# A change to a kernel

A Trainium2 kernel in raw Bass. Each change is traced through the code before it is run; then its result is given, and at the end why.

## The inputs

From the reference program:

~~~python
kernel_name = 'mk_adj_preln_d4_adj_256_09f4ef'
~~~

The reference program's inputs, by name, type and shape:

~~~text
x: float32 [2708, 256]
adj: float32 [2708, 2708]
L0_gnn_Wm: float32 [256, 256]
L0_gnn_al: float32 [64]
L0_gnn_ar: float32 [64]
L1_gnn_gat_W: float32 [3, 256, 256]
L1_gnn_gat_a: float32 [3, 512, 1]
L1_gnn_edge_Wih: float32 [768, 256]
L1_gnn_edge_Whh: float32 [768, 256]
L1_gnn_edge_bih: float32 [768]
L1_gnn_edge_bhh: float32 [768]
L1_gnn_node_Wih: float32 [768, 256]
L1_gnn_node_Whh: float32 [768, 256]
L1_gnn_node_bih: float32 [768]
L1_gnn_node_bhh: float32 [768]
L2_gnn_W: float32 [256, 512]
L3_gnn_W: float32 [256, 256]
L3_gnn_B: float32 [256]
~~~

## The kernel

This version passes the check below. Parts that the changes do not touch are left out, as marked.

~~~python
from contextlib import ExitStack
import numpy as np
import concourse.bass as bass
from concourse import mybir
F32 = mybir.dt.float32
F16 = mybir.dt.float16
BF16 = mybir.dt.bfloat16
FP8 = mybir.dt.float8e4
ALU = mybir.AluOpType
ACT = mybir.ActivationFunctionType
AX = mybir.AxisListType
RMAX = bass.bass_isa.ReduceOp.max
P = 128
def gnn_stack_kernel(nc, t_in, out):
    N, D = t_in["x"].shape[0], 256
    NREAL = out.shape[0]
    NT = N // P
    DC = D // P
    H0, F0 = 4, 64
    C0 = F0 + 1
    H1 = 3
# ... lines 22 to 25 left out
    G0 = [(0, 8), (8, 7), (15, 7)]
    GA = [(0, 6), (6, 8), (14, 8)]
# ... lines 28 to 41 left out
    WSCALE = 1024.0
    AGG_BANK = [0, 1, 3, 2]
    NORM_LAG = 3
    NRING = 6
# ... lines 46 to 53 stand in the diff
    W2SCALE = 32.0
    SUP = [(2 * s, 2 * s + 2) for s in range(NT // 2)]
# ... lines 56 to 58 left out
    QUARTER = NT * P // 2
    CHECK_L2 = 18
    assert N == NT * P and DC == 2
    with ExitStack() as ctx:
        def sb(name, shape, dt=F32):
            return ctx.enter_context(nc.sbuf_tensor(name, shape, dt))
        sems = {}
        def sem(name):
            if name not in sems:
                sems[name] = ctx.enter_context(nc.semaphore(name))
            return sems[name]
        AT = sb("AT", [P, NT, N], FP8)
        X = sb("X", [P, NT, D])
        ident = sb("ident", [P, P])
# ... lines 73 to 75 left out
        junk = scratch[:].bitcast(BF16)
        check_junk = scratch[:, 256:256 + QUARTER // 4].bitcast(FP8)
        mv = sb("mv", [P, NT, 2])
        ln = sb("ln", [P, 6, NT])
# ... lines 80 to 82 left out
        AR = 30054
        arena = sb("arena", [P, AR])
        PS = ctx.enter_context(nc.psum_tensor("PS", [P, 8, 512], F32))
        class Arena:
            def __init__(self):
                self.at = 0
            def take(self, *dims, dt=F32, size=4):
                n = int(np.prod(dims))
                words = -(-n * size // 4)
                words += words % 2
                v = arena[:, self.at:self.at + words]
                self.at += words
                assert self.at <= AR, (self.at, AR)
                if dt != F32:
                    v = v.bitcast(dt)
                v = v[:, 0:n]
                if len(dims) == 2:
                    v = v.rearrange("p (a b) -> p a b", a=dims[0])
                if len(dims) == 3:
                    v = v.rearrange("p (a b c) -> p a b c", a=dims[0], b=dims[1])
                if len(dims) == 4:
                    v = v.rearrange("p (a b c d) -> p a b c d", a=dims[0], b=dims[1], c=dims[2])
                return v
# ... lines 106 to 110 left out
        stg_at = a0.at
        STG = a0.take(4, 1024)
        stg_end = a0.at
# ... lines 114 to 117 left out
        a0w.at = e_at
# ... lines 119 to 122 left out
        a0.at = a0w.at
# ... lines 124 to 133 left out
        a0s = Arena()
        a0s.at = mask_at
        RAW = a0s.take(4, 3 * D)
        HALF = a0s.take(4, 2, 3 * D, dt=F16, size=2)
        assert a0s.at <= stg_at
# ... lines 139 to 144 stand in the diff
        HHL = a1.take(NT, 2, D, dt=F16, size=2)
# ... lines 146 to 154 stand in the diff
        WHHS = a1.take(DC, 2, 3 * D, dt=F16, size=2)
        assert a1.at <= stg_end
        gws_at = a1.at
        GWS = a1.take(DC, 2, 3 * D, dt=F16, size=2)
        late_at = a1.at
        ah = Arena()
        ah.at = late_at
# ... lines 162 to 171 left out
        tmp.at = rows_at
# ... lines 173 to 180 left out
        a2.at = rows_end
        MB1 = a2.take(1024)
        MB = [MB0, MB1]
        PW = a2.take(NRING, 1024, dt=BF16, size=2)
        assert a2.at <= gws_at
        a2.at = gws_at
        Y = a2.take(NRING, 1024, dt=mybir.dt.uint8, size=1)
# ... lines 188 to 190 left out
        a2.at = late_at
        EB2 = a2.take(N)
        a2.at = late_at
# ... lines 194 to 199 left out
        tmp.at = rows_at
# ... lines 201 to 207 left out
        a3.at = rows_end
# ... lines 209 to 215 left out
        a3.at = rows_at
# ... lines 217 to 220 left out
        a3.at = es_at
# ... lines 222 to 232 left out
        DN = sb("DN", [P, NT])
        NOTI = sb("NOTI", [P, P])
        identh = sb("identh", [P, P], F16)
        RDEG = sb("RDEG", [P, NT])
# ... lines 237 to 254 stand in the diff
        HW_D = nc.dram_tensor("hw_saved", [H1, P, NT, 2 * (D + 2)], F16, kind="Internal").ap()
        EL_D = nc.dram_tensor("el_rows", [NT, H0, P], F32, kind="Internal").ap()
        block = ctx.enter_context(nc.Block())
        adjT = t_in["adjT"].rearrange("(j p) i -> j p i", p=P)
        units0 = [(g, h) for g in range(len(GA)) for h in range(H0)]
        chunk0 = [(g, j) for g in range(len(GA)) for j in range(NT)]
        chunk3 = [(g, j) for g in range(len(G0)) for j in range(NT)]
        banks_before = []
        cnt = 0
        for g, h in units0:
            banks_before.append(cnt)
            cnt += GA[g][1]
        banks_before.append(cnt)
        stg_before = [16 * len(range(q, len(chunk0), 4)) for q in range(4)]
# ... lines 269 to 275 stand in the diff
                on_act = threshold_on_act(n, j)
                act_thr.append(act_thr[-1] + on_act)
# ... lines 278 to 295 left out
            return AGG_BANK[t % 4]
        pieces = ([("gatW", 0, c, WSCALE) for c in range(DC)] + [("edge_WihT", 1, c, WSCALE / AV) for c in range(DC)]
# ... lines 298 to 336 stand in the diff
            return eng.value_load(sens_any[0:1, 0:1], min_val=0, max_val=1)
        def link_on(eng, name):
            s = sem(name)
            state = [0]
            def link(ins):
                state[0] += 1
                ins.then_inc(s, 1)
                eng.wait_ge(s, state[0])
            return link
        @block.sync
        def _(sp):
# ... lines 348 to 350 left out
            def load_chunk(n):
                g, j = chunk0[n]
                b0, nb = GA[g]
                if 4 <= n < NT + 4:
                    sp.wait_ge(sem("stg_cast"), n - 3)
                if n >= NT + 4:
                    sp.wait_ge(sem("stg_used"), n - 3 - NT)
                sp.dma_start(STG[:, n % 4, 0:nb * P], adjT[j, :, b0 * P:(b0 + nb) * P]
                             ).then_inc(sem(f"stg{n % 4}"), 16)
            def load_el(n):
                g, h = units0[n]
                b0, nb = GA[g]
# ... lines 363 to 366 left out
                sp.dma_start(ELB[:, n % 2, 0:nb * P].rearrange("p (k q) -> p k q", q=P),
                             EL_D[b0:b0 + nb, h, :].partition_broadcast(P)).then_inc(sem(f"elb{n % 2}"), 16)
            def load_piece(raw, piece, name):
                which, k, c, _ = piece
                if which == "gatW":
                    sp.dma_start(raw.rearrange("p (h n) -> p h n", h=H1),
                                 t_in["gatW"][:, c * P:(c + 1) * P, :].rearrange("h p n -> p h n")).then_inc(sem(name), 16)
                elif which == "W2T":
                    for q in range(2):
                        row = (1 - q) * D + c * P
                        sp.dma_start(raw[:, q * D:(q + 1) * D], t_in["W2T"][row:row + P, :]).then_inc(sem(name), 16)
                else:
                    sp.dma_start(raw, t_in[which][c * P:(c + 1) * P, :]).then_inc(sem(name), 16)
            def save_piece(half, piece, name):
                which, k, c, _ = piece
                sp.dma_start(WS_D[k, :, c, :, :], half).then_inc(sem(name), 16)
# ... lines 383 to 386 left out
            sp.dma_start(A1[:], t_in["gat_a"]).then_inc(sem("w1"), 16)
            sp.dma_start(DN[:], t_in["diag"]).then_inc(sem("dn"), 16)
            sp.dma_start(GWT.rearrange("p (h c) d -> p h c d", h=H1),
                         t_in["gatWT"].rearrange("h (c p) k -> p h c k", p=P)).then_inc(sem("w1"), 16)
            for n in range(4, NT):
                load_chunk(n)
                i, odd = divmod(n - 5, 2)
                if odd == 1 and 0 <= i < len(pieces):
                    sp.wait_ge(sem("ws"), i + 1)
                    save_piece(HALF[:, i % 4, :, :], pieces[i], f"ws_out{i % 4}")
                    if i + 4 < len(pieces):
                        load_piece(RAW[:, i % 4, :], pieces[i + 4], f"raw{i % 4}")
            sp.wait_ge(sem("el_t"), 1)
            sp.dma_start(EL_D.rearrange("t h q -> (t h) q"), ELT[0:NT * H0, :]).then_inc(sem("el_rows"), 16)
            sp.wait_ge(sem("el_rows"), 16)
            load_el(0)
# ... lines 403 to 419 stand in the diff
                sp.dma_start(raw[0:3, 0:3 * D], t_in[ih].partition_broadcast(3)).then_inc(sem(name), 16)
                sp.dma_start(raw[0:3, 3 * D:4 * D], t_in[hh][2 * D:3 * D].partition_broadcast(3)).then_inc(sem(name), 16)
                sp.dma_start(rawb[0:3, :], t_in[hh][0:2 * D].partition_broadcast(3)).then_inc(sem(name), 16)
# ... lines 423 to 433 stand in the diff
            for t in range(NT):
                sp.wait_ge(sem("h1"), t + 1)
# ... lines 436 to 442 stand in the diff
            sp.dma_start(HT_D, HTS).then_inc(sem("ht_saved"), 16)
            sp.wait_ge(sem("et"), 1)
# ... lines 445 to 451 stand in the diff
                if t >= 4:
                    sp.wait_ge(sem("gru_x"), base + t - 3)
                sp.dma_start(to[:, t % 4, :], H_D[:, t, :]).then_inc(sem(f"hr{t % 4}"), 16)
# ... lines 455 to 469 stand in the diff
            load_h(0, HR, 0)
            load_h(1, HR, 0)
# ... lines 472 to 484 stand in the diff
                             ).then_inc(sem(f"hwst{t % 2}"), 16)
                if t == NT - 2:
                    sp.wait_ge(sem("ns_lo"), DC * len(SUP))
                    sp.wait_ge(sem("nb_mm"), 1)
                    sp.wait_ge(sem("ht_saved"), 16)
                    for i in range(2):
# ... lines 491 to 497 stand in the diff
            load_products(0, 3)
            sp.wait_ge(sem("nb_mm"), NT)
            load_maxima(1)
            sp.wait_ge(sem("gru_x"), NT)
            load_scores(EB2, 2)
# ... lines 503 to 527 stand in the diff
                    i = piece_at[m + 4]
                    sp.wait_ge(sem("ws"), len(pieces) + i)
                    load_piece(RAW2, pieces2[i], "raw0")
                old = m - 6
                n, j = divmod(old, NT)
                if old >= 0 and n % 3 == 2 and n < 8:
                    for c, (t0, t1) in enumerate(HWPART):
# ... lines 535 to 537 left out
                if m == 182:
                    sp.wait_ge(sem("ws"), len(pieces) + len(pieces2))
                    sp.wait_ge(sem("bias_n"), 1)
                    sp.wait_ge(sem("checked"), CHECK_ATT)
# ... lines 542 to 550 left out
                    sp.wait_ge(sem("checked"), i - 3)
                load_check(i, CK[:, q % 4, :], f"ck{q % 4}")
            def write_out(done, before):
                for g, (b0, nb) in enumerate(G0):
                    sp.wait_ge(sem(done), before + b0 + nb)
                    last = b0 + nb == NT
                    full = nb - 1 if last else nb
                    sp.dma_start(out[b0 * P:(b0 + full) * P, :].rearrange("(t p) d -> p t d", p=P),
                                 X[:, b0:b0 + full, :]).then_inc(sem("out"), 16)
# ... lines 560 to 563 left out
            with sp.If(layer3_needed(sp) == 1):
# ... lines 565 to 567 left out
                for m, (g, j) in enumerate(chunk3):
                    b0, nb = G0[g]
# ... lines 570 to 577 left out
        def _(pool):
# ... lines 579 to 586 left out
            pool.memset(ET[:], 1.0).then_inc(sem("consts"), 1)
# ... lines 588 to 593 left out
            pool.tensor_scalar(NOTI[:], ident[:], -1.0, 1.0, ALU.mult, ALU.add).then_inc(sem("consts"), 1)
            pool.tensor_copy(identh[:], ident[:]).then_inc(sem("consts"), 1)
            for t in range(NT):
                pool.wait_ge(sem(f"stg{t % 4}"), 16 * (t // 4 + 1))
                pool.tensor_copy(AT[:, t, 0:GA[0][1] * P], STG[:, t % 4, 0:GA[0][1] * P], saturate=False
                                 ).then_inc(sem("stg_cast"), 1)
                if t % 2 == 1 and t // 2 < len(pieces):
                    i = t // 2
                    pool.wait_ge(sem(f"raw{i % 4}"), 16 * (i // 4 + 1))
                    if i >= 4:
                        pool.wait_ge(sem(f"ws_out{i % 4}"), 16 * (i // 4))
                    split(RAW[:, i % 4, :], HALF[:, i % 4, :, :], pieces[i][3], 3 * D)
            pool.wait_ge(sem("coef"), 1)
            for t in range(NT):
                if t >= 3:
                    pool.wait_ge(sem("mov"), t - 2)
                pool.wait_ge(sem("htf"), t + 1)
                pool.tensor_tensor(TS[:, t % 3, :].rearrange("p (h b c) -> p h b c", h=H0, b=2)[:, :, 1, :],
# ... lines 612 to 617 stand in the diff
                pool.tensor_tensor(blk, blk, NOTI[:], ALU.mult, saturate=False).then_inc(sem("diag0"), 1)
# ... lines 619 to 622 left out
            for t in range(NT):
                pool.wait_ge(sem("h1"), t + 1)
# ... lines 625 to 629 left out
            def apply(t, base, hr):
# ... lines 631 to 670 stand in the diff
            for t in range(NT + 1):
# ... lines 672 to 677 left out
            with pool.If(layer3_needed(pool) == 1):
                m = 0
                for g, (b0, nb) in enumerate(G0):
                    for j in range(NT):
                        pool.wait_ge(sem("t_b"), NT + m + 1)
                        v = RCP[:, m % 2, 0:nb * P]
                        pool.tensor_tensor(v, v, DIST[:, m % 4, 0:nb * P], ALU.add).then_inc(sem("t_d"), 1)
# ... lines 685 to 688 left out
        def _(act):
            act.dma_start(WM[:, :, 0:D], t_in["Wm"].rearrange("(c p) n -> p c n", p=P)).then_inc(sem("w0"), 16)
            act.dma_start(WMT, t_in["WmT"].rearrange("(c p) n -> p c n", p=P)).then_inc(sem("w0"), 16)
            act.wait_ge(sem("consts"), 1)
            for h in range(H0):
                for q, name in enumerate(("al", "ar")):
                    act.dma_start(ALR[F0 * (h % 2):F0 * (h % 2) + F0, h // 2, q * H0 + h:q * H0 + h + 1],
                                  t_in[name].unsqueeze(1)).then_inc(sem("w0"), 16)
            def norm_sqrt(q, part=0):
                t0, t1 = norm_parts[q][part]
                count = parts_before(q) + part + 1
                act.wait_ge(sem("var"), count)
                act.activation(ln[:, 1, t0:t1], ln[:, 0, t0:t1], ACT.Sqrt).then_inc(sem("sqrt"), 1)
            def norm_ready(q, part=0):
                act.wait_ge(sem("rstd"), parts_before(q) + part + 1)
            def norm_block(q, t, full, high=None):
                act.activation(full, X[:, t, :], ACT.Relu, bias=ln[:, 5, t:t + 1],
                               scale=ln[:, 2, t:t + 1]).then_inc(sem(f"h{q}" if q < 3 else "h"), 1)
                if high is not None:
                    act.activation(high, X[:, t, :], ACT.Relu, bias=ln[:, 5, t:t + 1],
                                   scale=ln[:, 2, t:t + 1]).then_inc(sem(f"hi{q}"), 1)
            def norm(t):
# ... lines 711 to 714 left out
                act.activation(HS[:, t % 2, :], X[:, t, :], ACT.Relu, bias=ln[:, 5, t:t + 1],
                               scale=ln[:, 2, t:t + 1]).then_inc(sem("h"), 1)
# ... lines 717 to 719 left out
            for t in range(NT):
# ... lines 721 to 727 left out
                act.activation(HT0[:, t % 2, :], PS[:, t % 2, 0:D], ACT.Copy).then_inc(sem("hT"), 1)
# ... lines 729 to 731 left out
            for t in range(NT):
                act.wait_ge(sem("t_b"), t + 1)
# ... lines 734 to 745 stand in the diff
                m = n * NT + j
                if m >= NTHR:
                    act.wait_ge(sem("m_plus"), m - NTHR + 1)
                act.activation(THR[:, m % NTHR, 0:nb * P], ELB[:, n % 2, 0:nb * P], ACT.Sigmoid,
                               bias=ERB[:, j, h:h + 1], scale=SHARP, saturate=False).then_inc(sem("t_act"), 1)
            def evict(n):
                g, h = units0[n]
                b0, nb = GA[g]
                if n >= 1:
                    act.wait_ge(sem("x_l0"), n)
                for k in range(nb):
                    act.wait_ge(sem("bank_full"), banks_before[n] + k + 1)
                    for q in range(2):
                        act.activation(E[:, k, q * C0:(q + 1) * C0], PS[:, k, q * C0:(q + 1) * C0], ACT.Copy,
                                       scale=COEF[:, q, (b0 + k) * H0 + h:(b0 + k) * H0 + h + 1]
                                       ).then_inc(sem("bank_free"), 1)
            act.wait_ge(sem("mov"), NT)
            act.wait_ge(sem("u_mm"), 1)
# ... lines 764 to 771 stand in the diff
                        threshold(n, j)
# ... lines 773 to 775 left out
            for t in range(NT + 2):
# ... lines 777 to 788 left out
                if u >= 0 and u % 2 == 1:
                    act.wait_ge(sem("tr1"), u + 1)
                    act.activation(HTS[:, u, :], PS[:, 6 + u % 2, 0:D].bitcast(F16), ACT.Copy).then_inc(sem("hts_act"), 1)
            act.wait_ge(sem("fr_arg"), 1)
            act.activation(FR, FR, ACT.Exp).then_inc(sem("fr"), 1)
            def support_high(s, c):
# ... lines 795 to 797 left out
                act.activation(NSH[:, s % 2, c, 0, :], PS[:, c, 0:D], ACT.Copy).then_inc(sem("ns_hi"), 1)
# ... lines 799 to 818 left out
                    act.wait_ge(sem("p_ready"), m - NRING + 1)
                act.activation(Y[:, m % NRING, 0:nb * P], MB[n % 2][:, 0:nb * P], ACT.Relu,
                               bias=E1B[:, j * H1 + h:j * H1 + h + 1], saturate=False).then_inc(sem("y_act"), 1)
# ... lines 822 to 827 left out
                               ).then_inc(sem("p_ready"), 1)
# ... lines 829 to 863 left out
            act.wait_ge(sem("es_done"), NT * H1)
# ... lines 865 to 904 left out
                        act.activation(v, v, ACT.Square, bias=small[:, 17:18]).then_inc(sem("mov"), 1)
                        act.wait_ge(sem("mov"), NT + m + 1)
# ... lines 907 to 911 left out
        def _(dve):
# ... lines 913 to 921 left out
            def norm_scales(q, part=0):
                t0, t1 = norm_parts[q][part]
                count = parts_before(q) + part + 1
# ... lines 925 to 984 left out
                                  MOV[:, t, :, 0, :], ALU.subtract).then_inc(sem("mov"), 1)
            for t in range(NT):
                if t >= 3:
                    dve.wait_ge(sem("mov"), t - 2)
# ... lines 989 to 1006 left out
            def adj_words(m):
                b0, nb = GA[units0[m // NT][0]]
# ... lines 1009 to 1034 left out
            def head_out(n):
                g, h = units0[n]
                b0, nb = GA[g]
# ... lines 1038 to 1140 left out
            dve.tensor_scalar(small[0:H1, 28:28 + H1], ident[0:H1, 0:H1], small[0:H1, 24:25], None, ALU.mult).then_inc(sem("spread"), 1)
# ... lines 1142 to 1144 left out
            dve.tensor_tensor(E1[:], E2v, shift, ALU.add).then_inc(sem("e2"), 1)
            dve.wait_ge(sem("e2"), 1)
# ... lines 1147 to 1155 left out
            dve.wait_ge(sem("eT_mm"), 1)
            dve.tensor_copy(ET[0:NT * H1, :], PS[0:NT * H1, 5, 384:512]).then_inc(sem("et"), 1)
# ... lines 1158 to 1164 left out
            def products_low(t):
# ... lines 1166 to 1168 left out
                for h in range(H1):
                    dve.scalar_tensor_tensor(out=HWS[:, t % 2, h, D + 2:2 * D + 2],
# ... lines 1171 to 1197 stand in the diff
                if t >= 2:
                    dve.wait_ge(sem("blend"), base + t - 1)
                nb_bank = PS[:, gates_bank(t, base) + 2, :]
                link(dve.scalar_tensor_tensor(out=gt[:, t % 2, :], in0=trz[:, t % 2, 0:D], scalar=1.0, in1=nb_bank[:, D:2 * D],
                                              op0=ALU.add, op1=ALU.mult))
                dve.scalar_tensor_tensor(out=gt[:, t % 2, :], in0=gt[:, t % 2, :], scalar=0.5, in1=nb_bank[:, 0:D],
                                         op0=ALU.mult, op1=ALU.add).then_inc(sem("u"), 1)
# ... lines 1205 to 1210 left out
            def exponents(m):
# ... lines 1212 to 1214 left out
                dve.wait_ge(sem(f"mb{n % 2}"), 16 * (n // 2 + 1))
                if m >= NRING:
                    dve.wait_ge(sem("p_ready"), m - NRING + 1)
                dve.tensor_scalar(Y[:, m % NRING, 0:nb * P], MB[n % 2][:, 0:nb * P], E1B[:, j * H1 + h:j * H1 + h + 1],
                                  0.0, ALU.add, ALU.max, saturate=False).then_inc(sem("y_dve"), 1)
            def mask(m):
                n, j = divmod(m, NT)
                b0, nb = G0[units1[n][1]]
                e = first_of(m)
                dve.wait_ge(sem(first_sem[e]), first_count[e][m + 1])
# ... lines 1225 to 1229 left out
            for t in range(NT + 1):
# ... lines 1231 to 1237 left out
                for L in rows[1:-1]:
                    row_max(L)
# ... lines 1240 to 1244 left out
                    mask(0)
                    mask(1)
# ... lines 1247 to 1253 stand in the diff
                b0, nb = G0[g]
                if n == 0:
                    dve.wait_ge(sem("ht_saved"), 16)
                for k0 in range(0, nb, 2):
                    k1 = min(k0 + 2, nb)
                    dve.wait_ge(sem("bank_full1"), h * NT + b0 + k1)
                    link(dve.tensor_scalar(ln[:, 3, k0:k1], PS[:, k0:k1, D], TINY, float(H1), ALU.max, ALU.mult))
                    link(dve.reciprocal(ln[:, 4, k0:k1], ln[:, 3, k0:k1]))
                    for k in range(k0, k1):
# ... lines 1263 to 1268 left out
                        ins.then_inc(sem("es_done"), 1)
            def count_sensitive(i, buf):
                if i >= 1:
                    dve.wait_ge(sem("checked"), i)
                dve.scalar_tensor_tensor(out=check_junk, in0=buf, scalar=1.0, in1=buf, op0=ALU.is_lt, op1=ALU.logical_and,
                                         accum_out=sens_count[:, i:i + 1], saturate=False).then_inc(sem("checked"), 1)
            for m in range(len(units1) * NT):
                n, j = divmod(m, NT)
                if 2 < m + 2 < len(units1) * NT and first_of(m + 2) == 1:
                    exponents(m + 2)
# ... lines 1279 to 1295 stand in the diff
                    bias_part(m - CHECK_FIRST + 4, BR2, BP2, BIAS2)
                    if m == CHECK_FIRST - 2:
                        dve.sem_inc(sem("bias_n"), 1)
            attention_out(len(units1) - 1)
# ... lines 1300 to 1309 left out
            def product_low(b):
# ... lines 1311 to 1314 left out
                dve.scalar_tensor_tensor(out=X[:, b, :], in0=PS[:, 6 + i % 2, D:2 * D], scalar=1.0 / W2SCALE,
                                         in1=X[:, b, :], op0=ALU.mult, op1=ALU.add).then_inc(sem("z_add"), 1)
# ... lines 1317 to 1321 left out
            for t in range(STEPS):
                if t + 1 < NT:
                    support_half(t + 1)
                if t < NT:
                    blk = AT[:, t, t * P:(t + 1) * P]
# ... lines 1327 to 1356 left out
                    dve.wait_ge(sem("checked"), 2 * NT)
# ... lines 1358 to 1397 left out
        def _(pe):
# ... lines 1399 to 1441 left out
            for n, (g, h) in enumerate(units0):
                b0, nb = GA[g]
# ... lines 1444 to 1447 left out
                        pe.wait_ge(sem("mov"), js[-1] + 1)
# ... lines 1449 to 1516 left out
            pe.matmul(PS[:, 5, 2 * P:2 * P + H1], ET[0:H1, :], small[0:H1, 28:28 + H1], start=True, stop=True).then_inc(sem("top_all"), 1)
            support(0, 1, 0, 14)
            pe.wait_ge(sem("e2"), 1)
            pe.transpose(PS[0:NT * H1, 5, 384:512], E1[:].rearrange("p t h -> p (t h)"), ident[:]).then_inc(sem("eT_mm"), 1)
            support(0, 1, 14, NT)
            pe.wait_ge(sem("we"), 48)
            def gru_mm(t, base, x_half, h_half, wih, whh, bias):
# ... lines 1524 to 1526 left out
                bank = gates_bank(t, base)
# ... lines 1528 to 1532 left out
                pe.matmul(PS[:, bank, :], ones3[0:3, :], bias[0:3, 0:2 * D], start=False, stop=True).then_inc(sem("rz_mm"), 1)
# ... lines 1534 to 1540 left out
            for t in range(NT):
                s, c = divmod(t, 2)
                if s + 1 < len(SUP):
                    support(s + 1, c)
                products(t)
# ... lines 1546 to 1552 stand in the diff
                def x_half(c, a):
                    return NSH[:, s % 2, c, a, (t % 2) * P:(t % 2 + 1) * P]
# ... lines 1555 to 1557 left out
            pe.wait_ge(sem("mt"), 1)
            for n, (h, g) in enumerate(units1):
                b0, nb = G0[g]
                m = n * NT
                for js in rounds(2):
                    pe.wait_ge(sem("p_ready"), m + js[-1] + 1)
# ... lines 1564 to 1567 left out
                    for k in range(nb):
# ... lines 1569 to 1574 left out
                        if js[0] == 0 and n >= 1:
                            nb_old = G0[g - 1][1]
                            pe.wait_ge(sem("es_done"), h * NT + b0 - nb_old + min(k + 1, nb_old))
# ... lines 1578 to 1585 left out
                                ins.then_inc(sem("p_used"), 1)
# ... lines 1587 to 1596 stand in the diff
                for c in range(DC):
                    ins = pe.transpose(PS[:, 0, c * P:(c + 1) * P], ES[:, t, c * P:(c + 1) * P], ident[:])
# ... lines 1599 to 1630 left out
            pe.wait_ge(sem("es_done"), NT * (H1 - 1) + G0[-1][0] + 1)
            node_transposes(0)
            pe.wait_ge(sem("es_done"), NT * H1)
# ... lines 1634 to 1706 left out
def kernel(**inputs):
# ... lines 1708 to 1744 left out
    t_in = {k: nc.dram_tensor(f"in_{k}", v.shape, _mybir.dt.from_np(v.dtype), kind="ExternalInput").ap()
# ... lines 1746 to 1750 left out
~~~

## The check

Each version is built for the chip and then run in the instruction-level simulator with its race detector on. The run must end, and the outputs must be finite and agree with the reference within bounds. A version can fail by a data race, a semaphore race, a deadlock, NaN or inf, wrong values, a read of memory that it has not written, or a refusal by the build. The simulator fills memory that was never written with NaN and refuses most reads of bytes that still belong to an earlier tile.

## Change 1, to the kernel above

~~~diff
--- before.py
+++ after.py
@@ -46,8 +46,7 @@
     AV = 1.875
     TOP = 63.0
     AHEAD = 3
-    ROWS_SPLIT = 13
-    ROWS_EDGE = 73
+    ROWS_LAST = 20
     CHECK_FIRST = 122
     CHECK_ATT = 26
     PIECES_FIRST = 124
@@ -139,6 +138,11 @@
         GWT = THR.rearrange("p a b -> p (a b)").bitcast(F32).rearrange("p (a b) -> p a b", b=D)
         htf_at = GA[0][1] * P
         HTF = AT[:, :, htf_at:htf_at + 4 * H0 * C0].bitcast(F32)
+        ar = Arena()
+        ar.at = stg_at
+        RST = ar.take(2, 1024)
+        RSH = ar.take(2, 1024, dt=BF16, size=2)
+        assert ar.at <= stg_end
         THRi = THR.bitcast(mybir.dt.int32)
         MASKi = MASK.bitcast(mybir.dt.int32)
         a1 = Arena()
@@ -146,9 +150,10 @@
         HTS = a1.take(NT, 4 * P, dt=F16, size=2)
         a1.at = NT * (D + 2) + NT * D
         rows_at = a1.at
-        EB = a1.take(N)
-        AROW = a1.take(3, QUARTER)
+        EB = a1.take(2, N)
+        AROW = a1.take(2, QUARTER, dt=BF16, size=2)
         rows_end = a1.at
+        CROW = arena[:, rows_at + N:rows_end].rearrange("p (a b) -> p a b", a=3)
         NSH = a1.take(2, DC, 2, 2 * P, dt=F16, size=2)
         assert a1.at >= stg_at
         WIHS = a1.take(DC, 2, 3 * D, dt=F16, size=2)
@@ -237,18 +242,19 @@
         E1 = sb("E1", [P, NT, H1])
         E2 = sb("E2", [P, NT * H1])
         FR = ln[:, 0:H1, :].rearrange("p a b -> p (a b)")
-        M2 = sb("M2", [P, NT, 2, H1])
+        M2 = sb("M2", [P, 2, H1 * NT])
         A1 = sb("A1", [P, DC, H1])
         U1 = sb("U1", [P, DC, H1])
         U1S = sb("U1S", [P, DC, 2, H1 + 1], F16)
         E1B = sb("E1B", [P, NT * H1])
-        KM = sb("KM", [P, NT])
+        KM = ln[:, 4:6, :].rearrange("p a b -> p (a b)")
         DNS = sb("DNS", [P, NT])
         FRHL = sb("FRHL", [P, NT, H1, 2], F16)
         ET = sb("ET", [P, P])
         ones3 = sb("ones3", [4, P], BF16)
         EP_D = nc.dram_tensor("e_rows", [NT, H1, P], F32, kind="Internal").ap()
         MN_D = nc.dram_tensor("m_rows", [H1, NT, P], F32, kind="Internal").ap()
+        AH_D = nc.dram_tensor("adj_rows_half", [NT, P, N], BF16, kind="Internal").ap()
         HT_D = nc.dram_tensor("h_turned", [P, NT, 4 * P], F16, kind="Internal").ap()
         WS_D = nc.dram_tensor("w_halves", [3, P, DC, 2, 3 * D], F16, kind="Internal").ap()
         H_D = nc.dram_tensor("h_saved", [P, NT, D], F32, kind="Internal").ap()
@@ -269,7 +275,7 @@
         def threshold_on_act(n, j):
             if n == 0:
                 return True
-            return j % 5 not in (1, 3) if n < 2 * H0 else j % 5 != 3
+            return j % 7 != 3
         act_thr, dve_thr = [0], [0]
         for n in range(len(units0)):
             for j in range(NT):
@@ -298,39 +304,35 @@
                   + [("edge_WhhT", 2, c, WSCALE) for c in range(DC)])
         pieces2 = ([("node_WihT", 3, c, WSCALE) for c in range(DC)] + [("node_WhhT", 4, c, WSCALE) for c in range(DC)]
                    + [("W2T", 5, c, W2SCALE) for c in range(DC)])
-        casts_at = {}
-        n = NT
-        for u, count in enumerate((6, 6, 5, 5, 6, 6, 5, 5)):
-            for i in range(count):
-                casts_at[(u, 1 + 4 * i if i < 2 else 10 + 3 * (i - 2))] = n
-                n += 1
-        assert n == len(chunk0)
         def rounds(size):
             return ([list(range(size))] + [[j] for j in range(size, NT - size)] + [list(range(NT - size, NT))])
+        PAIRED = 2 * 2 * NT
+        MAXIMA = 2 * NT * H1
         def rows_before(t):
-            if t <= ROWS_SPLIT:
-                return -(-2 * NT * t // ROWS_SPLIT)
-            if t >= NT:
-                return ROWS_EDGE
-            return 2 * NT + max(0, -(-(ROWS_EDGE - 2 * NT) * (t - ROWS_SPLIT - 1) // (NT - ROWS_SPLIT - 1)))
-        row_at = {2 * i: ROWS_EDGE + i for i in range(2 * NT * H1 - ROWS_EDGE)}
+            return min(PAIRED, -(-PAIRED * t // ROWS_LAST))
+        def loads_before(t):
+            return max(2, -(-rows_before(t) // 2))
+        row_pieces = [(t, g) for t in range(NT) for g in range(len(G0))]
+        row_at = {5 * i // 2: 2 * NT + i for i in range(2 * NT)}
         check_at = {CHECK_FIRST + 2 * i: i for i in range(CHECK_ATT)}
         piece_at = {PIECES_FIRST + 10 * i: i for i in range(6)}
         assert max(row_at) < CHECK_FIRST - 2
-        def row_of(L):
-            h, i = divmod(L, 2 * NT)
-            return h, i // 2, i % 2
+        def half_of(L):
+            i = L % (2 * NT)
+            return i // 2, i % 2
+        def maxima_after(L):
+            return 2 * (L + 1) if L < 2 * NT else PAIRED + L + 1 - 2 * NT
         def diagonal_half(t):
             return t // (NT // 2)
         def first_of(m):
             if m < NRING:
                 return 1 if m % 2 else 0
             return 1 if m % 3 == 2 else 0
-        first_count = [[0], [0], [0]]
+        first_count = [[0], [0]]
         for m in range(3 * 3 * NT):
-            for e in range(3):
+            for e in range(2):
                 first_count[e].append(first_count[e][-1] + (first_of(m) == e))
-        first_sem = ["y_act", "y_dve", "y_pool"]
+        first_sem = ["y_act", "y_dve"]
         units1 = [(h, g) for h in range(H1) for g in range(len(G0))]
         def layer3_needed(eng):
             eng.wait_ge(sem("flag"), 1)
@@ -403,17 +405,39 @@
             load_el(1)
             for n in range(NT, NT + 4):
                 load_chunk(n)
+            def save_row(i):
+                t, g = row_pieces[i]
+                b0, nb = G0[g]
+                sp.wait_ge(sem("row_cast"), i + 1)
+                sp.dma_start(AH_D[t, :, b0 * P:(b0 + nb) * P], RSH[:, i % 2, 0:nb * P]
+                             ).then_inc(sem(f"ws_out{2 + i % 2}"), 16)
+            def stage_row(i):
+                t, g = row_pieces[i]
+                b0, nb = G0[g]
+                if i == 0:
+                    sp.wait_ge(sem("stg_used"), len(chunk0) - NT)
+                if i >= 2:
+                    sp.wait_ge(sem("row_cast"), i - 1)
+                sp.dma_start(RST[:, i % 2, 0:nb * P], t_in["adj"][t * P:(t + 1) * P, b0 * P:(b0 + nb) * P]
+                             ).then_inc(sem(f"raw{2 + i % 2}"), 16)
+                if i >= 1:
+                    save_row(i - 1)
             for u in range(len(units0)):
                 for j in range(NT):
-                    if (u, j) in casts_at and casts_at[(u, j)] + 4 < len(chunk0):
-                        load_chunk(casts_at[(u, j)] + 4)
+                    n = NT + 11 * u + j // 2 + 4
+                    if u < 4 and j % 2 == 0 and n < len(chunk0):
+                        load_chunk(n)
+                    i = 10 * (u - 4) + j // 2
+                    if u >= 4 and j % 2 == 0 and j < 20 and i < len(row_pieces):
+                        stage_row(i)
                     if j == 20 and u + 2 < len(units0):
                         load_el(u + 2)
             def load_halves(to, k, name):
                 sp.dma_start(to, WS_D[k]).then_inc(sem(name), 16)
             sp.wait_ge(sem("stg_used"), len(chunk0) - NT)
+            save_row(len(row_pieces) - 1)
             for i in range(4):
-                sp.wait_ge(sem(f"ws_out{i}"), 16 * len(range(i, len(pieces), 4)))
+                sp.wait_ge(sem(f"ws_out{i}"), 16 * (len(range(i, len(pieces), 4)) + (len(row_pieces) // 2 if i >= 2 else 0)))
             load_halves(WIHS, 1, "we")
             load_halves(WHHS, 2, "we")
             def load_bias(raw, rawb, ih, hh, name):
@@ -423,11 +447,11 @@
             sp.wait_ge(sem("x_l0"), len(units0))
             load_bias(BR, BRB, "edge_bih", "edge_bhh", "be")
             def load_row(L):
-                h, t, c = row_of(L)
-                if L >= 3:
-                    sp.wait_ge(sem("rmax"), L - 2)
-                sp.dma_start(AROW[:, L % 3, :], t_in["adj"][t * P:(t + 1) * P, c * QUARTER:(c + 1) * QUARTER]
-                             ).then_inc(sem(f"arow{L % 3}"), 16)
+                t, c = half_of(L)
+                if L >= 2:
+                    sp.wait_ge(sem("rmax"), maxima_after(L - 2))
+                sp.dma_start(AROW[:, L % 2, :], AH_D[t, :, c * QUARTER:(c + 1) * QUARTER]
+                             ).then_inc(sem(f"arow{L % 2}"), 16)
             def load_scores(to, h):
                 sp.dma_start(to.rearrange("p (t q) -> p t q", q=P), EP_D[:, h, :].partition_broadcast(P)
                              ).then_inc(sem(f"eb{h}"), 16)
@@ -436,7 +460,7 @@
                 sp.dma_start(H_D[:, t, :], H32R[:, t % 8, :]).then_inc(sem(saved_sem(t % 8)), 16)
                 if t == 10:
                     load_halves(GWS, 0, "we")
-            for L in range(3):
+            for L in range(2):
                 load_row(L)
             sp.wait_ge(sem("hts_act"), NT // 2)
             sp.wait_ge(sem("hts_dve"), NT // 2)
@@ -445,7 +469,8 @@
             sp.dma_start(EP_D.rearrange("t h q -> (t h) q"), ET[0:NT * H1, :]).then_inc(sem("ep"), 16)
             sp.wait_ge(sem("ep"), 16)
             sp.wait_ge(sem("bias_e"), 1)
-            load_scores(EB, 0)
+            load_scores(EB[:, 0, :], 0)
+            load_scores(EB[:, 1, :], 1)
             for i in range(8):
                 sp.wait_ge(sem(saved_sem(i)), 16 * saved_count(i))
             def load_h(t, to, base):
@@ -455,15 +480,15 @@
             def load_products(h, c):
                 t0, t1 = HWPART[c]
                 sp.dma_start(HW[:, t0:t1, :], HW_D[h, :, t0:t1, :]).then_inc(sem(f"hwb{c}"), 16)
-            def save_maxima(h):
-                sp.wait_ge(sem("mt"), h + 1)
-                sp.dma_start(MN_D[h], ET[0:NT, :]).then_inc(sem("mn"), 16)
+            def save_maxima(h, heads):
+                sp.wait_ge(sem("mt"), 1 if h < 2 else 2)
+                sp.dma_start(MN_D[h:h + heads].rearrange("h t q -> (h t) q"), ET[0:heads * NT, :]).then_inc(sem("mn"), 16)
             def load_maxima(n):
                 h, g = units1[n]
                 b0, nb = G0[g]
-                sp.wait_ge(sem("mn"), 16 * (h + 1))
+                sp.wait_ge(sem("mn"), 16 if h < 2 else 32)
                 if n >= 2:
-                    for e in range(3):
+                    for e in range(2):
                         sp.wait_ge(sem(first_sem[e]), first_count[e][(n - 1) * NT])
                 sp.dma_start(MB[n % 2][:, 0:nb * P].rearrange("p (t q) -> p t q", q=P),
                              MN_D[h, b0:b0 + nb, :].partition_broadcast(P)).then_inc(sem(f"mb{n % 2}"), 16)
@@ -472,13 +497,10 @@
             for t in range(NT):
                 if t + 2 < NT:
                     load_h(t + 2, HR, 0)
-                if t == ROWS_SPLIT:
-                    sp.wait_ge(sem("rmax"), 2 * NT)
-                    load_scores(EB, 1)
-                for L in range(rows_before(t + 1) if t else 3, rows_before(t + 2)):
+                for L in range(loads_before(t + 1) if t else 2, loads_before(t + 2)):
                     load_row(L)
                 if t == NT - 2:
-                    save_maxima(0)
+                    save_maxima(0, 2)
                     load_maxima(0)
                 sp.wait_ge(sem("hw_lo"), (H1 + 1) * (t + 1))
                 sp.dma_start(HW_D[:, :, t, :].rearrange("h p c -> p h c"), HWS[:, t % 2, :, :]
@@ -491,7 +513,7 @@
                         sp.wait_ge(sem(f"hwst{i}"), 16 * 9)
                     for c in range(3):
                         load_products(0, c)
-            for L in range(ROWS_EDGE, ROWS_EDGE + 3):
+            for L in range(2 * NT, 2 * NT + 2):
                 load_row(L)
             for i in range(2):
                 sp.wait_ge(sem(f"hwst{i}"), 16 * (NT // 2))
@@ -503,25 +525,22 @@
             def load_check(i, to, name):
                 t, c = divmod(i, 2)
                 sp.dma_start(to, t_in["adj"][t * P:(t + 1) * P, c * QUARTER:(c + 1) * QUARTER]).then_inc(sem(name), 16)
-            rows_all = 2 * NT * H1
             for m in range(len(units1) * NT):
                 n, j = divmod(m, NT)
                 h, g = units1[n]
-                if m in row_at and row_at[m] + 3 < rows_all:
-                    load_row(row_at[m] + 3)
+                if m in row_at and row_at[m] + 2 < 4 * NT:
+                    load_row(row_at[m] + 2)
                 if m + 6 in check_at:
                     i = check_at[m + 6]
                     if i < 3:
-                        sp.wait_ge(sem("rmax"), rows_all + i - 2)
+                        sp.wait_ge(sem("rmax"), MAXIMA)
                     else:
                         sp.wait_ge(sem("checked"), i - 2)
-                    load_check(i, AROW[:, (rows_all + i) % 3, :], f"arow{(rows_all + i) % 3}")
-                if n == 1 and j == 20:
-                    save_maxima(1)
+                    load_check(i, CROW[:, i % 3, :], f"stg{i % 3}")
                 if n == 2 and j == 0:
                     load_bias(BR2, BRB2, "node_bih", "node_bhh", "bn")
                 if n == 5 and j == 15:
-                    save_maxima(2)
+                    save_maxima(2, 1)
                 if j == (16 if n == 5 else 12) and 1 <= n and n + 1 < len(units1):
                     load_maxima(n + 1)
                 if m + 4 in piece_at:
@@ -612,6 +631,22 @@
                                    HTF[:, t, :].rearrange("p (h c) -> p h c", c=C0),
                                    COEF[:, 3, t * H0:(t + 1) * H0].unsqueeze(2).to_broadcast([P, H0, C0]),
                                    ALU.mult).then_inc(sem("t_d"), 1)
+            pool.wait_ge(sem("mov"), NT)
+            for n in range(NT, len(chunk0)):
+                g, j = chunk0[n]
+                b0, nb = GA[g]
+                pool.wait_ge(sem(f"stg{n % 4}"), 16 * (n // 4 + 1))
+                pool.tensor_copy(AT[:, j, b0 * P:(b0 + nb) * P], STG[:, n % 4, 0:nb * P], saturate=False
+                                 ).then_inc(sem("stg_used"), 1)
+            for i, (t, g) in enumerate(row_pieces):
+                b0, nb = G0[g]
+                pool.wait_ge(sem(f"raw{2 + i % 2}"), 16 * (i // 2 + 2))
+                if i >= 2:
+                    pool.wait_ge(sem(f"ws_out{2 + i % 2}"), 16 * (i // 2 + 1))
+                if b0 <= t < b0 + nb:
+                    blk = RST[:, i % 2, (t - b0) * P:(t - b0 + 1) * P]
+                    link(pool.tensor_tensor(blk, blk, NOTI[:], ALU.mult))
+                pool.tensor_copy(RSH[:, i % 2, 0:nb * P], RST[:, i % 2, 0:nb * P]).then_inc(sem("row_cast"), 1)
             for t in range(NT):
                 pool.wait_ge(sem("widened"), t + 1 if t < GA[2][0] else NT + t + 1)
                 blk = AT[:, t, t * P:(t + 1) * P]
@@ -631,40 +666,18 @@
                 pool.wait_ge(sem("blend"), base + t + 1)
                 link(pool.tensor_scalar(hr[:, t % 4, :], hr[:, t % 4, :], DN[:, t:t + 1], 1.0, ALU.mult, ALU.mult))
                 pool.tensor_tensor(X[:, t, :], X[:, t, :], hr[:, t % 4, :], ALU.add).then_inc(sem("gru_x"), 1)
-            def clear_diagonal(L):
-                h, t, half = row_of(L)
-                if half == diagonal_half(t):
-                    pool.wait_ge(sem(f"arow{L % 3}"), 16 * (L // 3 + 1))
-                    b = t % (NT // 2)
-                    blk = AROW[:, L % 3, b * P:(b + 1) * P]
-                    pool.tensor_tensor(blk, blk, NOTI[:], ALU.mult).then_inc(sem("row_diag"), 1)
-            for L in range(rows_before(1)):
-                clear_diagonal(L)
             for t in range(NT + 1):
                 if t < NT:
                     delta(t, 0, HR, GT)
-                    for L in range(rows_before(t + 1), rows_before(t + 2)):
-                        clear_diagonal(L)
                 if t >= 1:
                     apply(t - 1, 0, HR)
             pool.wait_ge(sem("hw_mm"), NT)
             for m in range(len(units1) * NT):
-                n, j = divmod(m, NT)
-                h, g = units1[n]
-                nb = G0[g][1]
-                if m in row_at:
-                    clear_diagonal(row_at[m])
-                if first_of(m) == 2:
-                    pool.wait_ge(sem(f"mb{n % 2}"), 16 * (n // 2 + 1))
-                    if m >= NRING:
-                        pool.wait_ge(sem("p_ready"), m - NRING + 1)
-                    pool.tensor_scalar(Y[:, m % NRING, 0:nb * P], MB[n % 2][:, 0:nb * P], E1B[:, j * H1 + h:j * H1 + h + 1],
-                                       0.0, ALU.add, ALU.max, saturate=False).then_inc(sem("y_pool"), 1)
                 if m in piece_at:
                     i = piece_at[m]
                     which, _, c, scale = pieces2[i]
                     if i == 0:
-                        pool.wait_ge(sem("rmax"), 2 * NT * H1)
+                        pool.wait_ge(sem("rmax"), MAXIMA)
                     pool.wait_ge(sem("raw0"), 32 + [16, 32, 48, 64, 96, 128][i])
                     half = [WIH2S, WHH2S, W2S][i // 2][:, c, :, :]
                     split(RAW2, half, scale, 2 * D if which == "W2T" else 3 * D)
@@ -734,12 +747,6 @@
                 act.wait_ge(sem("t_d"), t + 1)
                 act.activation(MOV[:, t, :, 0, :], TS[:, t % 3, :].rearrange("p (h c) -> p h c", c=C0), ACT.Copy
                                ).then_inc(sem("mov_hi"), 1)
-            def cast_chunk(n):
-                g, j = chunk0[n]
-                b0, nb = GA[g]
-                act.wait_ge(sem(f"stg{n % 4}"), 16 * (n // 4 + 1))
-                act.activation(AT[:, j, b0 * P:(b0 + nb) * P], STG[:, n % 4, 0:nb * P], ACT.Copy, saturate=False
-                               ).then_inc(sem("stg_used"), 1)
             def threshold(n, j):
                 g, h = units0[n]
                 nb = GA[g][1]
@@ -764,8 +771,6 @@
             for n, (g, h) in enumerate(units0):
                 act.wait_ge(sem(f"elb{n % 2}"), 16 * (n // 2 + 1))
                 for j in range(NT):
-                    if (n, j) in casts_at:
-                        cast_chunk(casts_at[(n, j)])
                     if j == EVICT_AT and n >= 1:
                         evict(n - 1)
                     if threshold_on_act(n, j):
@@ -1171,27 +1176,32 @@
                                              in0=PS[:, 2 + h // 2, (h % 2) * D:(h % 2 + 1) * D],
                                              scalar=E2[:, t * H1 + h:t * H1 + h + 1], in1=HWS[:, t % 2, h, 0:D],
                                              op0=ALU.mult, op1=ALU.subtract).then_inc(sem("hw_lo"), 1)
-            def row_max(L):
-                h, t, c = row_of(L)
-                dve.wait_ge(sem(f"arow{L % 3}"), 16 * (L // 3 + 1))
-                if diagonal_half(t) == c:
-                    dve.wait_ge(sem("row_diag"), h * NT + t + 1)
+            def row_max(i):
+                if i < PAIRED:
+                    L, h = divmod(i, 2)
+                    eb = EB[:, h, :]
+                else:
+                    L, h = i - 2 * NT, 2
+                    eb = EB2
+                t, c = half_of(L)
+                dve.wait_ge(sem(f"arow{L % 2}"), 16 * (L // 2 + 1))
                 dve.wait_ge(sem(f"eb{h}"), 16)
-                if L > 0:
-                    dve.wait_ge(sem("rmax"), L)
-                eb = EB2 if h == 2 else EB
-                dve.tensor_tensor_reduce(junk, AROW[:, L % 3, :], eb[:, c * QUARTER:(c + 1) * QUARTER], 1.0, 0.0,
-                                         ALU.mult, ALU.max, M2[:, t, c, h:h + 1]).then_inc(sem("rmax"), 1)
-                if L % (2 * NT) == 2 * NT - 1:
-                    dve.wait_ge(sem("rmax"), L + 1)
-                    if h >= 1:
-                        dve.wait_ge(sem("eT_mm"), h + 1)
-                    link(dve.tensor_tensor(KM[:], M2[:, :, 0, h], M2[:, :, 1, h], ALU.max))
-                    dve.tensor_scalar(KM[:], KM[:], -1.0, None, ALU.mult).then_inc(sem("e2"), 1)
-            def maxima_turned(h, src):
-                dve.wait_ge(sem("eT_mm"), h + 2)
-                dve.wait_ge(sem("ep") if h == 0 else sem("mn"), 16 * max(h, 1))
-                dve.tensor_copy(ET[0:NT, :], src).then_inc(sem("mt"), 1)
+                if i > 0:
+                    dve.wait_ge(sem("rmax"), i)
+                dve.tensor_tensor_reduce(junk, AROW[:, L % 2, :], eb[:, c * QUARTER:(c + 1) * QUARTER], 1.0, 0.0,
+                                         ALU.mult, ALU.max, M2[:, c, h * NT + t:h * NT + t + 1]).then_inc(sem("rmax"), 1)
+                if i == PAIRED - 1 or i == MAXIMA - 1:
+                    dve.wait_ge(sem("rmax"), i + 1)
+                    h0, h1 = (0, 2) if i < PAIRED else (2, 3)
+                    if h0 == 2:
+                        dve.wait_ge(sem("eT_mm"), 2)
+                    km = KM[:, 0:(h1 - h0) * NT]
+                    link(dve.tensor_tensor(km, M2[:, 0, h0 * NT:h1 * NT], M2[:, 1, h0 * NT:h1 * NT], ALU.max))
+                    dve.tensor_scalar(km, km, -1.0, None, ALU.mult).then_inc(sem("e2"), 1)
+            def maxima_turned(h, heads, bank):
+                dve.wait_ge(sem("eT_mm"), 2 if h < 2 else 3)
+                dve.wait_ge(sem("ep") if h == 0 else sem("mn"), 16)
+                dve.tensor_copy(ET[0:heads * NT, :], PS[0:heads * NT, bank, 0:P]).then_inc(sem("mt"), 1)
             def gru_new(t, base, trz, gt):
                 dve.wait_ge(sem("trz"), base + t + 1)
                 dve.wait_ge(sem("nb_mm"), base + t + 1)
@@ -1247,7 +1257,7 @@
                 for L in rows[1:][-1:]:
                     row_max(L)
                 if t == NT - 2:
-                    maxima_turned(0, PS[0:NT, 0, 0:P])
+                    maxima_turned(0, 2, 0)
                 gru_new(t, 0, TRZ, GT)
             def attention_out(n):
                 h, g = units1[n]
@@ -1279,17 +1289,15 @@
                 if m >= 2:
                     mask(m)
                 if m in row_at:
-                    row_max(row_at[m])
+                    row_max(PAIRED + row_at[m] - 2 * NT)
                 if m in check_at:
                     i = check_at[m]
-                    dve.wait_ge(sem(f"arow{(2 * NT * H1 + i) % 3}"), 16 * ((2 * NT * H1 + i) // 3 + 1))
-                    count_sensitive(i, AROW[:, (2 * NT * H1 + i) % 3, :])
+                    dve.wait_ge(sem(f"raw{1 + i % 3}"), 32 + 16 * (i // 3) + (0 if i % 3 == 0 else 16 * (len(row_pieces) // 2)))
+                    count_sensitive(i, CROW[:, i % 3, :])
                 if j == 4 and n >= 1:
                     attention_out(n - 1)
-                if (n, j) == (1, 18):
-                    maxima_turned(1, PS[0:NT, 7, 0:P])
                 if (n, j) == (5, 13):
-                    maxima_turned(2, PS[0:NT, 7, 0:P])
+                    maxima_turned(2, 1, 7)
                 if m == CHECK_FIRST - 4:
                     bias_sum(BR2, BRB2, "bn", 48)
                 if CHECK_FIRST - 4 <= m < CHECK_FIRST - 1:
@@ -1546,7 +1554,7 @@
                 pe.wait_ge(sem("ns_lo"), DC * (s + 1))
                 if t == NT - 2:
                     pe.wait_ge(sem("e2"), 2)
-                    pe.transpose(PS[0:NT, 0, 0:P], KM[:], ident[:]).then_inc(sem("eT_mm"), 1)
+                    pe.transpose(PS[0:2 * NT, 0, 0:P], KM[:, 0:2 * NT], ident[:]).then_inc(sem("eT_mm"), 1)
                 if t == 0:
                     pe.wait_ge(sem("et"), 1)
                     pe.wait_ge(sem("bias_e"), 1)
@@ -1587,10 +1595,10 @@
                     if js[-1] == NT - 1:
                         pe.wait_ge(sem("bank_full1"), h * NT + b0 + nb)
                         pe.sem_inc(sem("p_used"), 1)
-                    if (n, js[-1]) in ((1, 12), (5, 9)):
-                        pe.wait_ge(sem("e2"), 3 + n // 3)
-                        pe.wait_ge(sem("es_done"), (n // 3) * NT + G0[0][1])
-                        pe.transpose(PS[0:NT, 7, 0:P], KM[:], ident[:]).then_inc(sem("eT_mm"), 1)
+                    if (n, js[-1]) == (5, 9):
+                        pe.wait_ge(sem("e2"), 3)
+                        pe.wait_ge(sem("es_done"), NT + G0[0][1])
+                        pe.transpose(PS[0:NT, 7, 0:P], KM[:, 0:NT], ident[:]).then_inc(sem("eT_mm"), 1)
             def node_transposes(t):
                 if t >= 1:
                     pe.wait_ge(sem("sh"), t)
~~~

### Trace

1. Hunks in order.
- Constants: `ROWS_LAST` replaces the split and edge.
- `RST`, `RSH` are laid over `STG`.
- `EB` becomes two rows, `AROW` two bf16 slots, and `CROW` a view of the same words.
- `M2` is reshaped; `KM` becomes `ln[:, 4:6, :]`; `AH_D` is new in DRAM.
- Thresholds, row schedule and counters are rewritten; the `y_pool` entry goes.
- Sync: chunk loads moved; `stage_row`, `save_row` added; `load_row` reads `AH_D`; `save_maxima` takes a head count; checks load into `CROW` on `stg{i % 3}`.
- Pool: takes the chunk casts and the row casts; `clear_diagonal` and the `y_pool` part go.
- Act: `cast_chunk` goes.
- DVE: `row_max`, `maxima_turned` rewritten; checks read `CROW`.
- PE: the transposes of `KM` change.

2. Sizes. `G0` sums to 22, so NT=22, N=2816, QUARTER=1408. Before: 2816 + 3·1408 = 7040 words. After: 5632 for `EB` plus 2·1408·2/4 = 1408 for `AROW`, 7040 again, so `rows_end` does not move. `CROW` spans 7040−2816 = 4224 = 3·1408 words. `RST` takes 2048 words and `RSH` 1024, under the 4096 of `STG`.

3. Chunk loads. n = 22+11u+j/2+4 gives 26..36 at u=0, 37..47 at u=1, 48..58 at u=2, 59..65 at u=3: all 40 remaining chunks once. Chunk 26 waits `stg_used` 1, the cast of chunk 22, the same slot 2. The Pool loop casts 22..65, 44 increments. Can it overwrite `HTF` too early? `HTF` covers AT columns 768 to 1808, and the casts begin after `pool.wait_ge(sem("mov"), NT)`, whose last increment follows the use of every `TS` built from `HTF`. The printed readers are covered; lines 989-1006 are not shown.

4. Row staging. `stage_row(0)` waits `stg_used` 44, so the staging bytes are free. Pieces 2 and 3 left `raw2` and `raw3` at 16 each; Pool's i=0 waits raw2 ≥ 16·(0+2) = 32, exactly the first staged row. i=2 waits `ws_out2` 32: 16 from weights, 16 from row 0. The end, i=65, waits raw3 16·34 = 544 = 16 + 33·16. Sync's i=2 waits `row_cast` 1 before it refills slot 0. Before reading `AH_D`, Sync waits `ws_out2` and `ws_out3` for 16·(1+33). Every load of `AH_D` is ordered behind the completed stores.

5. Row maxima. `load_row(2)` waits rmax ≥ maxima_after(0) = 2, both heads' reads of slot 0. L=44 waits maxima_after(42) = 86, again both heads of row 42. L=46 waits maxima_after(44) = 88+1 = 89. `row_max(88)` has L=44, waits `arow0` 16·23, and loads 0,2,..,44 are 23. These counts agree. `first_of` never returned 2, so dropping `y_pool` loses no work.

6. `KM` over `ln`. Question: does anything else write `ln[:, 4, :]` between the write and the transpose? Head 2 ends at m = 5·43//2 = 107 with KM[:, 0:22], which is `ln[:, 4, 0:22]`. At n=5, j=4 (m=114) DVE runs `attention_out(4)`, whose lines include `link(dve.reciprocal(ln[:, 4, k0:k1], ln[:, 3, k0:k1]))` for k up to 7. PE transposes after js[-1]==9 of n=5, having waited `p_ready` 120, while DVE masks m=115 onward only after that `attention_out`. The transpose therefore reads reciprocals for tiles 0..6 of head 2 in place of negated maxima. This is a wrong value that would appear in later outputs, with no missing order on the printed lines.

7. Check loads. Who signals the arrival of `CROW`? Sync: `load_check(i, CROW[:, i % 3, :], f"stg{i % 3}")`. DVE: `dve.wait_ge(sem(f"raw{1 + i % 3}"), 32 + 16 * (i // 3) + ...)`. The producer raises `stg0..2`, the consumer waits on `raw1..3`. The names differ, so the values of `raw` decide.

8. Value of `raw1`. `pieces` has six entries (gatW, Wih, Whh, two each). Slot 1 carries pieces 1 and 5, so Pool already required raw1 ≥ 32 at i=5. `row_pieces` touch only raw2 and raw3, and `pieces2` only raw0. At check i=0 the threshold is 32 + 0 + 0 = 32, met long before. The wait therefore holds nothing back.

9. Is there another order between that DMA and the read? Sync issues check 0 at m=116, after `rmax` reaches MAXIMA, which protects the earlier readers of these bytes. It does not tell DVE that the DMA landed. In `count_sensitive(0, ...)` the only extra wait is guarded by `if i >= 1`. The intervening DVE waits on printed lines concern `mb`, `p_ready`, `bank_full1` and similar, none raised by this DMA. By the Trainium skill's DMA page, data has landed only once the full increment on that DMA's own semaphore has arrived; nothing waits on it here. Thus the DMA write of `CROW[:, 0, :]` and the DVE read at m=122 are unordered on every schedule.

10. Check i=1, at m=124. It waits raw2 ≥ 32 + 0 + 16·33 = 560. Printed increments of raw2: 16 for piece 2 and 33·16 = 528, total 544. No printed line supplies the last 16, since the check raised `stg1`. DVE would stop there for ever, with Sync later held on `checked`. It follows the unordered read of i=0 in DVE's own order.

11. Remaining places. ET rows 0:44 are rewritten after `ep`; the heads 0 and 1 transpose writes 44 partitions of bank 0 after e2 ≥ 2; head 2 waits `mn` 16 before it reuses ET. PAIRED work ends by row count 88 at t=20 under `ROWS_LAST`, before the transpose of t=20 needs it. Waits on `diag0` and the adjacency words lie in omitted lines.

12. Ranking. The unordered read of `CROW` at m=122 comes first and does not depend on timing; the hang at m=124 would come next; the overwritten `KM` would show only in the outputs. The forecast is a data race between the check's DMA and DVE's count.

Verdict before the run: it fails with a data race (chance of passing: 3 in 100).

### Result

The version failed with a data race.

~~~text
RaceCondition: Single-core race (core 0)
READ(arena) without proper synchronization with prior op WRITE(arena) that updates stg0 to 288, but this READ only waited on stg0 >= 272. The prior op is SDMA packets on HWDGE queue of SP (qSPDynamicHW) engines 0,1,2,3,4,5,6,7,8,9,10,11,12,13,14,15 (#413 on engine 0).
Prior Instruction I-881 :  SP DMACopy wait:S[rmax]>=132 out=[dt.float32@arena_set+14124:[[30054, 128], [1, 1408]]] in=[dt.float32@in_adj_set:[[2816, 128], [1, 1408]]] queue=qSPDynamicHW mode=Copy oob_is_err=True cce_op=AluOpType.bypass single_packet=False ant_dge_precooked=True  update:S[stg0]+=16
Current Instruction I-8968 : DVE TensorScalarPtr wait:S[raw1]>=32 out=[dt.float8e4@scratch_set+1024:[[2816, 128], [1, 1408]], dt.float32@sens_count_set:[[44, 128], [1, 1]]] in=[dt.float32@arena_set+14124:[[30054, 128], [1, 1408]], 1, dt.float32@arena_set+14124:[[30054, 128], [1, 1408]]] op0=AluOpType.is_lt reverse0=False op1=AluOpType.logical_and reverse1=False apply_transpose=False is_tensor_scalar_addr=False is_scalar_tensor_tensor=True is_tensor_tensor_scan=False negate_second_output=False  update:S[checked]++1
~~~

## Trying a fix

Steps 7 to 9 found it: I-881 raises `stg0` to 288, while I-8968 waits only for `raw1` at 32. Check loads must raise `raw1` to `raw3`, with first thresholds 48, 560 and 560. Step 6's overwritten `KM` needs `ln[:, 5, :]` for head 2.

~~~diff
--- before.py
+++ after.py
@@ -537,5 +537,5 @@
                     else:
                         sp.wait_ge(sem("checked"), i - 2)
-                    load_check(i, CROW[:, i % 3, :], f"stg{i % 3}")
+                    load_check(i, CROW[:, i % 3, :], f"raw{1 + i % 3}")
                 if n == 2 and j == 0:
                     load_bias(BR2, BRB2, "node_bih", "node_bhh", "bn")
@@ -1196,5 +1196,5 @@
                     if h0 == 2:
                         dve.wait_ge(sem("eT_mm"), 2)
-                    km = KM[:, 0:(h1 - h0) * NT]
+                    km = KM[:, 0:2 * NT] if h0 == 0 else KM[:, NT:2 * NT]
                     link(dve.tensor_tensor(km, M2[:, 0, h0 * NT:h1 * NT], M2[:, 1, h0 * NT:h1 * NT], ALU.max))
                     dve.tensor_scalar(km, km, -1.0, None, ALU.mult).then_inc(sem("e2"), 1)
@@ -1293,5 +1293,5 @@
                 if m in check_at:
                     i = check_at[m]
-                    dve.wait_ge(sem(f"raw{1 + i % 3}"), 32 + 16 * (i // 3) + (0 if i % 3 == 0 else 16 * (len(row_pieces) // 2)))
+                    dve.wait_ge(sem(f"raw{1 + i % 3}"), 32 + 16 * (i // 3) + (16 if i % 3 == 0 else 16 * (len(row_pieces) // 2)))
                     count_sensitive(i, CROW[:, i % 3, :])
                 if j == 4 and n >= 1:
@@ -1599,5 +1599,5 @@
                         pe.wait_ge(sem("e2"), 3)
                         pe.wait_ge(sem("es_done"), NT + G0[0][1])
-                        pe.transpose(PS[0:NT, 7, 0:P], KM[:, 0:NT], ident[:]).then_inc(sem("eT_mm"), 1)
+                        pe.transpose(PS[0:NT, 7, 0:P], KM[:, NT:2 * NT], ident[:]).then_inc(sem("eT_mm"), 1)
             def node_transposes(t):
                 if t >= 1:
~~~

Each check read now waits for its own DMA: `raw1` goes from 32 to 48, `raw2` and `raw3` from 544 to 560, and each refill follows `checked`. `stg_before` again describes the `stg` counts for later use. Head 2's maxima stay clear of the reciprocal in `ln[:, 4, :]`. The remaining risk is a left-out use of `ln[:, 5, :]` or of `raw1` to `raw3`, or a later fault that the race hid; the printed counts make a pass more likely than not. Chance of passing: 82 in 100.

The patched version passed the check.

The run confirms that the message is gone and the check passes; the patched version was not run on a chip. The two `raw` hunks cure the fault, add no order beyond the load that is read, and give up nothing of the change. "Needs" is unproven for the `KM` hunks. That `stg_before` serves "later use" is a guess at left-out lines.

## Why change 1 failed

The deciding rule is from the DMA page of the Trainium skill: once the full increment on that DMA's own semaphore has arrived, its data has landed; here DVE waited on `raw1`, which the check load does not raise. The earlier kernel raised `arow{(rows_all + i) % 3}` from the check load and waited in DVE on the same semaphore, counted to include that load, which protected the read. A chip could count the previous bytes of those words, so it would be harmed too.

The trace in hindsight. The forecast of the trace was right, and steps 7 to 9 decided it.

Step 6's overwrite of `ln[:, 4, 0:7]` at m = 114, after the write at m = 107, stands on the printed lines. Its "This is a wrong value that would appear in later outputs", and step 12's "the overwritten `KM` would show only in the outputs", are not proven. The failing run stopped before any output was compared, and the patched version had already moved head 2's maxima away.

Step 10's second fault holds by count (560 wanted, 544 supplied) but was not run. The patched version lacks it, since its check load adds the missing 16 to `raw2`.

Step 3 leaves lines 989-1006 unseen; the pass raises no fault there.

To carry over. When a DMA's completion semaphore is renamed or reused in a change, match the name in `then_inc` with the name in the wait that orders the consumer, whether its own or one on another engine that it follows, and count earlier increments so that the threshold includes that very load.
